# A change to a kernel

A Trainium2 kernel in raw Bass. Each change is traced through the code before it is run; then its result is given, and at the end why.

## The inputs

From the reference program:

~~~python
kernel_name = 'mk_adaln_ffn_d1_seqx_r4_e3c43f'
~~~

The reference program's inputs, by name, type and shape:

~~~text
x: float32 [16, 256, 512]
cond_2048: float32 [16, 512]
L0_cond_W_emb: float32 [512, 1024]
L0_cond_b_emb: float32 [1024]
L0_cond_g_norm: float32 [512]
L0_cond_W_qkv: float32 [512, 1536]
L0_cond_g_q: float32 [32]
L0_cond_g_k: float32 [32]
L0_cond_W_out: float32 [512, 512]
L0_ffn_w_fc: float32 [2048, 512]
L0_ffn_w_proj: float32 [512, 2048]
~~~

## The kernel

This version passes the check below. Parts that the changes do not touch are left out, as marked.

~~~python
from contextlib import ExitStack
import concourse.bass as bass
from concourse import mybir
F32 = mybir.dt.float32
F16 = mybir.dt.float16
BF16 = mybir.dt.bfloat16
ACT = mybir.ActivationFunctionType
ALU = mybir.AluOpType
AX = mybir.AxisListType.X
P = 128
B, N, D = 16, 256, 512
HEADS = 16
DH = D // HEADS
F = 4 * D
TT = N // P
KT = D // P
FT = F // P
HPG = P // DH
GROUPS = HEADS // HPG
# ... lines 20 to 25 left out
STACK_ROWS = MROW + 1
ROW_COPIES = 4
LO_Q, HI_Q, HI_K, LO_K = range(4)
# ... lines 29 to 40 left out
BEHIND = 2
# ... lines 42 to 91 left out
def place(h):
    return h % HPG * GROUPS + h // HPG
def nth(b, per, k):
    return b * per + k
# ... lines 96 to 103 left out
def first(b):
    return isinstance(b, int) and b == 0
# ... lines 106 to 119 left out
def held(b):
    return isinstance(b, int) and b == 1
def square_at(b):
    return FIRST_SQUARE_AT if first(b) else SECOND_SQUARE_AT if held(b) else SQUARE_AT
# ... lines 124 to 131 left out
def norm_at(b):
    return FIRST_NORM_AT if first(b) else SECOND_NORM_AT if held(b) else NORM_AT
def turn_uses(i):
    _, ffn, att, qkv, pre = stages(i)
# ... lines 136 to 147 left out
def adaln_ffn_kernel(nc, x, xT, condT, w_emb, b_emb, g_norm, g_qk, w_qkv, w_out, w_fcT, w_projT, out):
    with ExitStack() as ctx:
# ... lines 150 to 153 left out
        def sem(name):
            return ctx.enter_context(nc.semaphore(name))
# ... lines 156 to 161 left out
        ident = sb("ident", [P, P])
# ... lines 163 to 185 left out
        xT_sb = sb("xT_sb", [P, KT, N])
# ... lines 187 to 191 left out
        rx = sb("rx", [P, TT])
        rx_row = nc.dram_tensor("rx_row", (P, TT), F32).ap()
        rx_all = sb("rx_all", [P, N])
        xn_hi = sb("xn_hi", [P, KT, N], F16)
        xn_lo = sb("xn_lo", [P, KT, N], F16)
# ... lines 197 to 200 left out
        qkT = sb("qkT", [P, GROUPS, 4, N], F16)
        stk = sb("stk", [P, HEADS, 2, N], F16)
# ... lines 203 to 205 left out
        mrow = sb("mrow", [P, N], F16)
        p_hi = sb("p_hi", [P, BEHIND + 1, TT, N], F16)
        p_lo = sb("p_lo", [P, BEHIND + 1, TT, N], F16)
        rden = sb("rden", [P, TT, HPG])
        o_sb = sb("o_sb", [P, 2, TT, P])
        oT_hi = sb("oT_hi", [P, GROUPS, N], F16)
        oT_lo = sb("oT_lo", [P, GROUPS, N], F16)
# ... lines 213 to 218 left out
        yT_hi = sb("yT_hi", [P, KT, N], F16)
        yT_lo = sb("yT_lo", [P, KT, N], F16)
# ... lines 221 to 224 left out
        accf = sb("accf", [P, 2, N])
        st = sb("st", [P, 2, TT])
        st_sum = sb("st_sum", [P, 2 * TT])
        st2 = sb("st2", [P, TT])
        var2 = sb("var2", [P, TT])
        rs2 = sb("rs2", [P, TT])
        c1 = sb("c1", [P, TT])
        c2 = sb("c2", [P, TT])
        c12 = sb("c12", [P, 1])
        neg_c2 = sb("neg_c2", [P, 1])
        res = sb("res", [P, D])
        u = xT_sb
        emb_raw = stk[:, :, :, :].rearrange("p h a n -> p (h a n)").bitcast(F32)
        fc_raw = fc_t[:, :, :].rearrange("p k n -> p (k n)").bitcast(F32)
        hs_raw = hs[:, :, :, :].rearrange("p a u n -> p (a u n)").bitcast(F32)
        proj_raw = proj_t[:, :, :].rearrange("p k n -> p (k n)").bitcast(F32)
        hg_raw = hg[:, :, :].rearrange("p u n -> p (u n)")
        hq_raw = hq[:, :, :].rearrange("p u n -> p (u n)")
        wq_raw = [fc_raw[:, 0:F], fc_raw[:, F:2 * F], hs_raw[:, 0:F]]
        wo_raw = fc_raw[:, 0:F]
        ffn_raw = [[proj_raw[:, 0:F], proj_raw[:, F:2 * F], hs_raw[:, F:2 * F], hg_raw[:, 0:F]],
                   [hq_raw[:, 0:F], hq_raw[:, F:2 * F], hs_raw[:, 0:F], hg_raw[:, F:2 * F]]]
        QB = [bank("QA"), bank("QB")]
        T = bank("T")
        FB = [bank("F0"), bank("F1")]
        SB = [bank("SA"), bank("SB")]
        PV = bank("PV")
        MB = [[FB[1], PV, QB[0], QB[1]]] * 2 + [[SB[0], PV, QB[0], QB[1]]] * 2
        MB_FIRST = [[FB[1], PV, QB[0], QB[1]], [FB[0], T, SB[0], SB[1]]] * 2
        ld_cond = sem("ld_cond")
        ld_const = sem("ld_const")
        ld_gqk = sem("ld_gqk")
        ld_emb = [sem(f"ld_emb{k}") for k in range(KT)]
        ld_wq = [sem(f"ld_wq{w}") for w in range(3)]
        ld_wo = sem("ld_wo")
        ld_fc = [sem(f"ld_fc{k}") for k in range(4)]
        ld_proj = [sem(f"ld_proj{k}") for k in range(4)]
        ld_xT = sem("ld_xT")
        ld_xtok = sem("ld_xtok")
# ... lines 264 to 269 stand in the diff
        st_out = sem("st_out")
        c_id = sem("c_id")
        c_row = sem("c_row")
        c_ones16 = sem("c_ones16")
        c_pool = sem("c_pool")
        emb_done = sem("emb_done")
        emb_copied = sem("emb_copied")
        emb_turned = sem("emb_turned")
        s_bemb = sem("s_bemb")
        s_mod = sem("s_mod")
        s_gk = sem("s_gk")
        ld_ones = sem("ld_ones")
        wq_h = sem("wq_h")
        wq_l = sem("wq_l")
        fc_round = sem("fc_round")
        proj_round = sem("proj_round")
        wo_i = sem("wo_i")
        wo_h = sem("wo_h")
        s_abs = sem("s_abs")
        s_tot = sem("s_tot")
        s_gam = sem("s_gam")
        s_thr = sem("s_thr")
        s_cut = sem("s_cut")
        s_fcut = sem("s_fcut")
        s_sign = sem("s_sign")
        s_cs = sem("s_cs")
        y_done = sem("y_done")
        fc_done = sem("fc_done")
        proj_done = sem("proj_done")
        max_done = sem("max_done")
        s_done = sem("s_done")
        pv_done = sem("pv_done")
        qk_done = sem("qk_done")
        vproj_done = sem("vproj_done")
        turned = sem("turned")
        ssx_r = sem("ssx_r")
# ... lines 306 to 322 left out
        max_r = sem("max_r")
# ... lines 324 to 327 left out
        u_r = sem("u_r")
# ... lines 329 to 342 left out
        unturned = sem("unturned")
        rs1_r = sem("rs1_r")
        rx_r = sem("rx_r")
# ... lines 346 to 360 left out
        def wait_scaled(engine, b):
            if early(b):
                engine.wait_ge(unturned, turn(b - 2, ("rms", 0)) + 1)
            else:
                engine.wait_ge(u_r, nth(b, KT, KT) - 1)
        def piece_bank(b, n):
            if held(b) and n == 2:
                return FB[1]
            return SB[n - 2] if first(b) and n >= 2 else QB[n % 2]
        def maxima_bank(b, g, j):
            return (MB_FIRST if first(b) else MB)[g][j]
        def score_banks(b):
            return SB + QB if last(b) else SB
        def score_bank(b, h):
            if first(b) and h in (2, 3):
# ... lines 376 to 378 left out
        def score_before(b, h):
            return h - 4 if first(b) and h < 6 else h - len(score_banks(b))
        def proj_bank(b, t, cols):
            return QB[0] if last(b) and t == 0 and cols == HALVES[1] else FB[t]
        def y_bank(b, t):
            return (PV if last(b) else FB[1]) if t else T
        def residue(b):
            return xtok if last(b) else xres
        def ternary_rows(w, k):
            return fc_t[:, k, :] if w == 0 else proj_t[:, 4 * k:4 * k + 4, :].rearrange("p k n -> p (k n)")
        def nothing():
            pass
        C_POOL = 7
        block = ctx.enter_context(nc.Block())
        @block.sync
        def _(sp):
            for k in range(KT):
                sp.dma_start(emb_raw[:, k * 2 * D:(k + 1) * 2 * D], w_emb.rearrange("(p k) n -> k p n", k=KT)[k]
                             ).then_inc(ld_emb[k], 16)
                if k == 0:
                    sp.dma_start(cond_sb[:, :, :], condT.rearrange("(p k) b -> p k b", k=KT)).then_inc(ld_cond, 16)
            for dst, src in ((bemb_sb[:, :], b_emb), (gn_sb[:, :], g_norm)):
                sp.dma_start(dst, src).then_inc(ld_const, 16)
            def fc_weights(ks):
                for k in ks:
                    sp.dma_start(ffn_raw[0][k], w_fcT[k * P:(k + 1) * P, :]).then_inc(ld_fc[k], 16)
            def proj_weights(ks):
                for k in ks:
                    if k == 2:
                        sp.wait_ge(wq_l, WQ_LOW_DONE[2])
                    sp.dma_start(ffn_raw[1][k].rearrange("p (k n) -> p k n", k=KT),
                                 w_projT[k * KT * P:(k + 1) * KT * P, :].rearrange("(k p) n -> p k n", p=P)
                                 ).then_inc(ld_proj[k], 16)
            def input_tokens(b):
                if live(b - 1):
                    sp.wait_ge(ssx_r, nth(b - 1, TT, TT))
                sp.dma_start(xtok[:, :, :], x_t[b]).then_inc(ld_xtok, 16)
            def store_rms(b):
# ... lines 417 to 423 stand in the diff
                sp.dma_start(stk[MROW:MROW + 1, :, 0, :], mrow[0:HEADS, :]).then_inc(dma_m, 16)
            def iteration(i):
                late, ffn, att, qkv, pre = stages(i)
                if pre is not None and not (isinstance(i, int) and i == 0):
                    input_tokens(pre)
                if isinstance(i, int) and i == -1:
                    fc_weights((0, 1))
                if pre is not None:
                    if live(pre - 1):
                        sp.wait_ge(xlo_r, nth(pre - 1, KT, KT))
                    sp.dma_start(xT_sb[:, :, :], xT[pre]).then_inc(ld_xT, 16)
                if isinstance(i, int) and i == -1:
                    fc_weights((2, 3))
                    sp.wait_ge(wq_l, 1)
                    sp.dma_start(wo_raw.rearrange("p (k n) -> p k n", k=KT),
                                 w_out.rearrange("(k p) n -> p k n", p=P)).then_inc(ld_wo, 16)
                    proj_weights(PROJ_ABS_ORDER)
                if pre is not None and not early(pre) and not held(pre) and not held(qkv):
                    store_rms(pre)
                if att is not None and not first(att):
                    maxima_row(i, att)
                if pre is not None and not early(pre) and not held(pre) and not held(qkv):
                    spread_rms(pre)
                if last(ffn):
                    sp.wait_ge(ssx_r, nth(ffn, TT, TT))
                    sp.dma_start(xtok[:, :, :], x_t[ffn]).then_inc(ld_last, 16)
                if late is not None:
                    if last(late):
                        sp.wait_ge(out_r, nth(late, TT, 1))
                        sp.dma_start(out_t[late][:, 1:2, :], residue(late)[:, 1:2, :]).then_inc(st_out, 16)
                        for n, cols in enumerate(HALVES):
                            sp.wait_ge(out_r, nth(late, TT, 2 + n))
                            sp.dma_start(out_t[late][:, 0:1, cols], residue(late)[:, 0:1, cols]).then_inc(st_out, 16)
                    else:
                        sp.wait_ge(out_r, nth(late, TT, TT))
                        sp.dma_start(out_t[late], xres[:, :, :]).then_inc(st_out, 16)
                if ffn is not None and not last(ffn):
# ... lines 461 to 469 stand in the diff
                    if att is not None:
                        sp.wait_ge(s_done, nth(att, HEADS, HEADS))
# ... lines 472 to 479 stand in the diff
                        for c, lead in ((1, LO_Q), (2, HI_Q)):
                            sp.dma_start(stk[DH * c:DH * c + DH, dst, :, :], qkT[src, :, lead:lead + 3:2, :]
                                         ).then_inc(dma_stk[j], 16)
                if held(pre):
                    sp.wait_ge(dma_m, nth(pre - 1, 16, 16))
                    input_tokens(pre + 1)
            iteration(-2)
            for w in range(3):
                sp.dma_start(wq_raw[w].rearrange("p (k n) -> p k n", k=KT),
                             w_qkv[:, w * D:(w + 1) * D].rearrange("(k p) n -> p k n", p=P)).then_inc(ld_wq[w], 16)
            sp.dma_start(gqk_sb[:, :], g_qk).then_inc(ld_gqk, 16)
            sp.wait_ge(emb_done, 1)
            sp.wait_ge(c_row, 1)
            sp.dma_start(stk[MROW:STACK_ROWS, :, 1, :], mrow[0:HEADS, :]).then_inc(ld_ones, 16)
            iteration(-1)
            for i in range(B + 2):
                iteration(i)
            sp.wait_ge(st_out, nth(B - 1, 16, 48))
        @block.gpsimd
        def _(pool):
            pool.memset(ones16[:, :], 1.0).then_inc(c_ones16, 1)
            pool.memset(ident[:, :], 0.0).then_inc(c_id, 1)
            pool.memset(mrow[0:HEADS, :], 1.0).then_inc(c_row, 1)
            pool.wait_ge(c_id, 1)
            pool.affine_select(out=ident[:, :], in_=ident[:, :], compare_op=ALU.not_equal, fill=1.0, base=0,
                               pattern=[[-1, P]], channel_multiplier=1).then_inc(c_pool, 1)
            pool.memset(ones[:, :], 1.0).then_inc(c_pool, 1)
            pool.memset(half[:, :], -0.5).then_inc(c_pool, 1)
            pool.memset(magic[:, :], MAGIC).then_inc(c_pool, 1)
            pool.memset(unmagic[:, :], -MAGIC).then_inc(c_pool, 1)
            pool.memset(sq[:, :, :, DH:DH + 1], EPS * QKV_SCALE ** 2).then_inc(c_pool, 1)
            pool.memset(v_hi[:, :, :, DH:VW], 1.0).then_inc(c_pool, 1)
            pool.wait_ge(c_pool, C_POOL)
            def first_weights():
                pool.wait_ge(rqk_r, 4)
                pool.wait_ge(rx_r, 2)
                pool.wait_ge(ld_wo, 16)
                for k in range(KT):
                    blk = wo_raw[:, k * D + k * P:k * D + (k + 1) * P]
                    pool.tensor_tensor(blk, blk, ident[:, :], ALU.add).then_inc(wo_i, 1)
# ... lines 520 to 527 left out
            def iteration(i):
# ... lines 529 to 534 left out
                def rms(b):
                    pool.wait_ge(msx_r, nth(b, 1, 1))
                    pool.tensor_tensor(rx[:, :], msx[:, :], half[:, 0:TT], ALU.pow).then_inc(rx_r, 1)
# ... lines 538 to 589 left out
        def _(pe):
            def keep_busy(bank, count):
                for _ in range(count):
                    pe.matmul(bank[:, :], ones16[:, :], ones16[:, 0:1].to_broadcast([P, 512]), start=True, stop=True)
# ... lines 594 to 598 left out
            for k in range(KT):
                pe.wait_ge(ld_emb[k], 16)
                for n in range(2):
                    mm = pe.matmul(FB[n][0:B, :], cond_sb[:, k, :], w_emb_sb[:, k, n * D:(n + 1) * D],
                                   start=(k == 0), stop=(k == KT - 1))
            mm.then_inc(emb_done, 1)
            keep_busy(SB[0], 4)
            pe.wait_ge(emb_copied, 2)
            for m in range(2 * KT):
                mm = pe.transpose(PV[:, m * B:(m + 1) * B], xn1[0:B, m // KT, m % KT * P:(m % KT + 1) * P],
                                  ident[0:B, 0:B])
            mm.then_inc(emb_turned, 1)
# ... lines 611 to 614 left out
            def column_sums(c):
                pe.wait_ge(s_sign, SIGNS.index((1, c)) + 1)
                for k in range(4 * c, 4 * c + 4):
                    mm = pe.matmul(FB[0][:, :], ones16[:, :], proj_t[:, k, :], start=(k == 0), stop=(k == FT - 1))
                if c == 3:
                    mm.then_inc(s_cs, 1)
            def split_mm(dst, x_hi, x_lo, w_hi, w_lo, first, last):
                pe.matmul(dst, x_hi, w_hi, start=first, stop=False)
# ... lines 623 to 628 left out
            def first_pieces(n):
# ... lines 630 to 632 left out
                def low_input():
                    for k in range(KT):
                        pe.wait_ge(xlo_r, k + 1)
                        mm = pe.matmul(dst, xn_lo[:, k, rows], wq_hi[:, k, cols], start=False,
                                       stop=(n == 0 and k == KT - 1))
                    return mm
                def low_weight():
                    pe.wait_ge(wq_l, WQ_LOW_DONE[w] - w)
                    for k in range(KT):
                        if k == KT // 2:
                            pe.wait_ge(wq_l, WQ_LOW_DONE[w])
                        mm = pe.matmul(dst, xn_hi[:, k, rows], wq_lo[:, k, cols], start=False,
                                       stop=(n == 1 and k == KT - 1))
                    return mm
                if n == 0:
                    keep_busy(SB[0], 4)
                    for done in (1, KT - 1):
                        pe.wait_ge(u_r, done)
# ... lines 651 to 661 left out
            def iteration(i):
# ... lines 663 to 667 left out
                def value_proj(t, k):
                    if k == 0 and first(qkv):
                        pe.wait_ge(wq_l, WQ_LOW_DONE[2])
                    if k == 0:
                        pe.wait_ge(qkn_r, nth(qkv, 4, (1 if first(qkv) else 3) + t))
                    mm = qkv_mm(QB[t][:, :], t, 2, k)
                    if k == KT - 1:
                        mm.then_inc(vproj_done, 1)
                def second(b, t, e, cols=slice(0, D)):
# ... lines 677 to 679 left out
                    for k in range(2 * e, 2 * e + 2):
                        col = (k % 2) * N + t * P
# ... lines 682 to 684 left out
                        mm = pe.matmul(dst, hs[:, 1, k // 2, col:col + P], proj_t[:, k, cols],
                                       start=False, stop=(k == FT - 1))
                    if e == UNITS - 1:
                        mm.then_inc(proj_done, 1)
                def y_turn(t):
# ... lines 690 to 692 left out
                    elif att is not None:
                        pe.wait_ge(max_r, nth(att, HEADS, HPG + 1))
                    else:
                        pe.wait_ge(o_r, nth(ffn, GROUPS, GROUPS))
                    for k in range(KT):
                        mm = pe.transpose(y_bank(ffn, t)[:, k * P:(k + 1) * P], xn1[:, t, k * P:(k + 1) * P], ident[:, :])
                    mm.then_inc(turned, 1)
                def group_max(g):
# ... lines 701 to 709 left out
                    elif not first(att):
                        pe.wait_ge(max_r, nth(att, HEADS, HPG * g))
# ... lines 712 to 715 left out
                    else:
                        pe.wait_ge(max_r, HPG * (g - 1))
                    if g == 2 and ffn is not None:
                        pe.wait_ge(xn1_r, nth(ffn, TT, 1))
                    for t in range(TT):
                        for j in range(HPG):
                            rows = slice(DH * j, DH * j + DH)
                            mm = pe.matmul(maxima_bank(att, g, j)[:, t * N:(t + 1) * N], qkT[rows, g, HI_Q, t * P:(t + 1) * P],
                                           qkT[rows, g, HI_K, :], start=True, stop=True)
                    mm.then_inc(max_done, 1)
                def scores(h):
                    if h < GROUPS:
                        pe.wait_ge(dma_stk[h], nth(att, 16 * ROW_COPIES, 16 * ROW_COPIES))
                    if h == 0:
                        pe.wait_ge(dma_m, nth(att, 16, 16))
                        if isinstance(att, int) and att == 0:
                            pe.wait_ge(ld_ones, 16)
                    if first(att) and h == 3:
                        pe.wait_ge(s_gam, 2)
                    used = score_before(att, h)
                    if used < 0:
                        pe.wait_ge(max_r, nth(att, HEADS, HEADS))
                    else:
                        pe.wait_ge(plo_r, nth(att, HEADS, used + 1))
                    for t in range(TT):
                        mm = pe.matmul(score_bank(att, h)[:, t * N:(t + 1) * N], stk[0:STACK_ROWS, place(h), 1, t * P:(t + 1) * P],
                                       stk[0:STACK_ROWS, place(h), 0, :], start=True, stop=True)
                    mm.then_inc(s_done, 1)
                def values(h):
                    g, j = h // HPG, h % HPG
                    pe.wait_ge(plo_r, nth(att, HEADS, h + 1))
                    if h == 0:
                        pe.wait_ge(vlo_r, nth(att, TT, TT))
                    if j == 0 and (g > 0 or live(att - 1)):
                        pe.wait_ge(o_r, nth(att, GROUPS, g) if g else nth(att - 1, GROUPS, GROUPS))
                    for t in range(TT):
                        dst = PV[:, (t * HPG + j) * VW:(t * HPG + j + 1) * VW]
                        for k in range(TT):
                            ph = p_hi[:, h % (BEHIND + 1), k, t * P:(t + 1) * P]
                            pe.matmul(dst, ph, v_hi[:, k, h, :], start=(k == 0), stop=False)
                            pe.matmul(dst[:, 0:DH], ph, v_lo[:, k, h, :], start=False, stop=False)
                            mm = pe.matmul(dst, p_lo[:, h % (BEHIND + 1), k, t * P:(t + 1) * P], v_hi[:, k, h, :],
                                           start=False, stop=(k == TT - 1))
                    mm.then_inc(pv_done, 1)
# ... lines 760 to 765 stand in the diff
                def between(item):
                    kind, n, c = item
                    if kind == "qkv" and qkv is not None:
                        t, w = PIECES[n]
                        if n == 0 and held(qkv):
                            pe.wait_ge(xlo_r, nth(qkv, KT, c + 1))
                        elif n == 0 and c == 0 and not first(qkv):
                            pe.wait_ge(xlo_r, nth(qkv, KT, KT))
                        if c == 0:
                            if first(qkv) and n < 2:
                                pass
                            elif first(qkv):
                                pe.wait_ge(wq_l, WQ_LOW_DONE[w])
                            elif held(qkv) and n == 2:
                                pe.wait_ge(s_gam, 2)
                            elif n >= 2:
                                pe.wait_ge(qkn_r, nth(qkv, 4, n - 1))
                            elif att is not None:
                                pe.wait_ge(max_r, nth(att, HEADS, HEADS))
                        if first(qkv) and n < 2:
                            if c == 0:
                                first_pieces(n)
                        else:
                            mm = qkv_mm(piece_bank(qkv, n)[:, :], t, w, c)
                            if c == KT - 1:
                                mm.then_inc(qk_done, 1)
                    if kind == "proj" and ffn is not None:
                        if last(ffn) and n == 0:
                            for cols in HALVES:
                                second(ffn, n, c, cols)
                        else:
                            second(ffn, n, c)
                    if kind == "v" and qkv is not None:
                        value_proj(n, c)
                if ffn is not None:
# ... lines 801 to 804 left out
                    for t, k in sorted(steps) if att is None else steps:
# ... lines 806 to 811 left out
                        mm = split_mm(SB[t][:, :], oT_hi[:, k, t * P:(t + 1) * P], oT_lo[:, k, t * P:(t + 1) * P],
                                      wo_hi[:, k, :], wo_lo[:, k, :], k == 0, k == KT - 1)
                        if k == KT - 1:
                            mm.then_inc(y_done, 1)
# ... lines 816 to 829 left out
                def up(n, cols):
                    for m in range(2):
                        dst = FB[(n + 1) % 2][:, m * N + cols.start:m * N + cols.stop]
                        for k in range(KT):
                            w = fc_t[:, k, (2 * n + m) * P:(2 * n + m + 1) * P]
                            pe.matmul(dst, w, yT_hi[:, k, cols], start=(k == 0), stop=False)
                            mm = pe.matmul(dst, w, yT_lo[:, k, cols], start=False, stop=(k == KT - 1))
                    return mm
                def up_high_first(n, t):
                    cols = slice(t * P, (t + 1) * P)
                    pe.wait_ge(yhi_r, nth(ffn, TT, t + 1))
                    for m in range(2):
                        dst = FB[(n + 1) % 2][:, m * N + cols.start:m * N + cols.stop]
# ... lines 843 to 847 left out
                        for k in range(KT):
                            mm = pe.matmul(dst, fc_t[:, k, (2 * n + m) * P:(2 * n + m + 1) * P], yT_lo[:, k, cols],
                                           start=False, stop=(k == KT - 1))
                    return mm
                late_units(0)
                if ffn is not None:
                    y_turn(0)
                if att is not None:
                    group_max(1)
                late_units(1)
                if last(ffn):
                    pe.wait_ge(res_r, nth(late, TT, 1))
                    up_high_first(0, 0)
                if ffn is not None:
                    y_turn(1)
                late_units(2)
                if last(ffn):
                    pe.wait_ge(res_r, nth(late, TT, 2))
                    up(1, slice(0, P))
                if att is not None:
                    group_max(2)
                for n in range(UNITS):
                    if ffn is not None:
                        if n == 0 and not last(ffn):
                            pe.wait_ge(unturned, turn(i, ("y", 1)) + 1)
                        if first(ffn) and n == 0:
                            pe.wait_ge(s_fcut, 2)
                            pe.wait_ge(s_sign, 2)
                        if first(ffn) and n == 1:
                            pe.wait_ge(s_cs, 2)
                        if n >= 2:
                            pe.wait_ge(gelu_r, nth(ffn, UNITS, n - 1))
                        elif late is not None:
                            pe.wait_ge(res_r, nth(late, TT, n + 1))
                        if last(ffn) and n == 0:
                            up_high_first(0, 1).then_inc(fc_done, 1)
                        else:
                            up(n, slice(P if last(ffn) and n < 2 else 0, N)).then_inc(fc_done, 1)
# ... lines 886 to 891 stand in the diff
                            mm = pe.transpose(T[0:HEADS, t * P:(t + 1) * P], rowmax[:, t, :], ident[:, :])
                        mm.then_inc(turned, 1)
                        if isinstance(i, int) and i == 0:
                            weight_sums(1)
                            keep_busy(PV, 6)
                if not first(att):
                    for item in QKV[0]:
                        between(item)
                for h in range(HEADS):
                    if att is not None:
                        if first(att):
                            if h == 0:
                                for ahead in range(4):
                                    scores(ahead)
                            elif h > 3:
                                scores(h)
                        elif not last(att):
                            scores(h)
                        else:
                            if h == 0:
                                scores(0)
                                scores(1)
                            if h + 2 < HEADS:
                                scores(h + 2)
                    for item in filler(i, h):
                        between(item)
                    if att is not None and h >= BEHIND:
                        values(h - BEHIND)
                    if last(att) and h == HEADS - 1:
                        keep_busy(SB[0], 2)
                    if isinstance(i, int) and i == -1 and h == FIRST_V_AT:
                        weight_sums(0)
                    kind, n = turn_at(i).get(h, (None, 0))
                    if kind == "piece" and qkv is not None:
                        pe.wait_ge(qkn_r, nth(qkv, 4, n + 1))
                        open_turn(("piece", n))
                        for k in range(KT):
                            mm = pe.transpose(T[:, k * P:(k + 1) * P], qkn[:, n % 2, k * P:(k + 1) * P], ident[:, :])
                        mm.then_inc(turned, 1)
                    if kind == "rms" and pre is not None and early(pre):
                        pe.wait_ge(rx_r, nth(pre, 1, 1))
                        open_turn(("rms", 0))
                        for t in range(TT):
                            mm = pe.matmul(T[:, t * P:(t + 1) * P], rx[:, t:t + 1].to_broadcast([P, P]),
                                           ident[:, :], start=True, stop=True)
                        mm.then_inc(turned, 1)
                    if kind == "heads" and att is not None:
                        heads_turn(n)
                    if kind == "stats" and ffn is not None:
                        pe.wait_ge(fold_r, nth(ffn, 1, 1))
                        open_turn(("stats", 0))
                        for s in range(2):
                            for t in range(TT):
                                mm = pe.transpose(T[:, (s * TT + t) * P:(s * TT + t + 1) * P],
                                                  accf[:, s, t * P:(t + 1) * P], ident[:, :])
                        mm.then_inc(turned, 1)
                for item in END:
                    if isinstance(item, tuple):
                        if not first(qkv):
                            between(item)
                    elif att is not None:
                        values(item)
                if last(att):
                    for item in LAST_END:
                        between(item)
                if att is not None:
                    heads_turn(GROUPS - 1)
            run(iteration, nothing, nothing, nothing)
        @block.scalar
        def _(act):
            def qkv_weights(ws):
                for w in ws:
                    act.wait_ge(ld_wq[w], 16)
                    act.activation(wq_hi[:, :, w * D:(w + 1) * D], wq_raw[w].rearrange("p (k n) -> p k n", k=KT),
                                   ACT.Identity, scale=WQ_SCALE).then_inc(wq_h, 1)
            def magnitudes(w, k):
                done = 4 * w + (PROJ_ABS_ORDER.index(k) if w else k)
                act.wait_ge((ld_fc, ld_proj)[w][k], 16)
                if done:
                    act.wait_ge(s_abs, done)
                act.activation(acc[:, :, :].rearrange("p s n -> p (s n)").bitcast(BF16), ffn_raw[w][k], ACT.Abs,
                               accum_out=parts[:, w, k:k + 1]).then_inc(s_abs, 1)
            def signs(w, k):
                if w:
                    act.wait_ge(proj_round, k + 1)
                else:
                    act.wait_ge(fc_round, POOL_ROUNDS.index(k) + 1)
                if w:
                    act.wait_ge(s_fcut, k // 2 + 1)
                act.activation(ternary_rows(w, k), ffn_raw[w][k], ACT.Sign, bias=unmagic[:, 0:1]).then_inc(s_sign, 1)
            def input_hi(b):
# ... lines 983 to 990 stand in the diff
                act.wait_ge(ld_xtok, nth(b, 16, 16))
                if live(b - 1):
                    act.wait_ge(msx_r, nth(b - 1, 1, 1))
                for t in range(TT):
                    if t or live(b - 1):
                        act.wait_ge(ssx_r, nth(b, TT, t) if t else nth(b - 1, TT, TT))
                    act.activation(junk[:, :], xtok[:, t, :], ACT.Square, accum_out=ssx[:, t:t + 1]
                                   ).then_inc(ssx_r, 1)
            def iteration(i):
                late, ffn, att, qkv, pre = stages(i)
                if qkv is not None and not held(qkv) and not first(ffn):
                    input_hi(qkv)
                if isinstance(i, int) and i == -1:
                    qkv_weights((1, 2))
                if first(ffn):
                    signs(1, 2)
                    signs(1, 3)
                def normed(t):
                    act.wait_ge(nb1_r, nth(ffn, TT, t + 1))
                    act.activation(xn1[:, t, :], SB[t][:, :], ACT.Identity, bias=nb1[:, t:t + 1],
                                   scale=rs1[:, t:t + 1]).then_inc(xn1_r, 1)
                def y_hi(t):
                    act.wait_ge(turned, turn(i, ("y", t)) + 1)
                    if live(ffn - 1) and t == 0:
                        act.wait_ge(fc_done, nth(ffn - 1, UNITS, UNITS))
                    act.activation(yT_hi[:, :, t * P:(t + 1) * P], y_bank(ffn, t)[:, :].rearrange("p (k n) -> p k n", k=KT),
                                   ACT.Copy).then_inc(yhi_r, 1)
                if last(ffn):
                    normed(0)
                    y_hi(0)
                    normed(1)
                    y_hi(1)
                elif ffn is not None:
                    normed(0)
                    normed(1)
                    y_hi(0)
                    y_hi(1)
                if first(ffn):
# ... lines 1029 to 1035 left out
                if first(ffn):
                    act.preload_act_table(ACT.Gelu)
                if pre is not None and not held(pre) and not held(qkv):
                    input_squares(pre)
                if first(att):
# ... lines 1041 to 1045 left out
                if ffn is not None and not first(ffn):
# ... lines 1047 to 1064 left out
                for h in range(HEADS):
# ... lines 1066 to 1091 left out
                    if held(pre) and h == 0 or held(qkv) and h == 1:
# ... lines 1093 to 1095 left out
                    if first(qkv) and h == FIRST_V_AT:
# ... lines 1097 to 1102 left out
                    if kind == "piece" and qkv is not None:
                        t, w = PIECES[n]
                        act.wait_ge(turned, turn(i, ("piece", n)) + 1)
                        if n == 1 and first(qkv):
                            act.wait_ge(s_gk, 1)
                        if n == 0 and live(qkv - 1):
                            for j in range(HPG):
                                act.wait_ge(dma_stk[j], nth(qkv - 1, 16 * ROW_COPIES, 16 * ROW_COPIES))
                        act.activation(qkT[:, :, (HI_Q, HI_K)[w], t * P:(t + 1) * P], T[:, :].rearrange("p (k n) -> p k n", k=KT),
# ... lines 1112 to 1116 left out
                if qkv is not None and not first(qkv):
# ... lines 1118 to 1120 left out
                if qkv is not None and not first(qkv):
# ... lines 1122 to 1135 left out
            def heads_hi(i, att, g):
# ... lines 1137 to 1139 left out
                act.activation(oT_hi[:, g, :], T[:, 0:N], ACT.Copy).then_inc(ohi_r, 1)
# ... lines 1141 to 1143 left out
        def _(dve):
# ... lines 1145 to 1209 left out
            def row_max(att, k):
                g, j = k // HPG, k % HPG
# ... lines 1212 to 1214 left out
                dve.tensor_reduce(rowmax[:, :, col:col + 1].rearrange("p t o -> p (t o)"),
                                  maxima_bank(att, g, j)[:, :].rearrange("p (t n) -> p t n", t=TT), AX, ALU.max
                                  ).then_inc(max_r, 1)
# ... lines 1218 to 1242 left out
            def heads_out(att, g):
                dve.wait_ge(pv_done, nth(att, HEADS, HPG * (g + 1)))
                pv = PV[:, 0:TT * HPG * VW].rearrange("p (t j w) -> p t j w", t=TT, j=HPG)
# ... lines 1246 to 1249 left out
                dve.tensor_tensor(o_sb[:, g % 2, :, :].rearrange("p t (j d) -> p t j d", j=HPG), pv[:, :, :, 0:DH],
                                  rden[:, :, :].unsqueeze(3).to_broadcast([P, TT, HPG, DH]), ALU.mult
                                  ).then_inc(o_r, 1)
            def heads_lo(att, g):
                dve.wait_ge(ohi_r, nth(att, GROUPS, g + 1))
                dve.tensor_tensor(oT_lo[:, g, :], T[:, 0:N], oT_hi[:, g, :], ALU.subtract).then_inc(unturned, 1)
            def result(b, t):
# ... lines 1257 to 1261 left out
                if first(b):
# ... lines 1263 to 1267 left out
                if t and last(b):
                    dve.wait_ge(ld_last, 16)
                elif t:
                    dve.wait_ge(ld_xres, nth(b, 16, 16))
                dve.scalar_tensor_tensor(residue(b)[:, t, :], res[:, :], c2[:, t:t + 1], residue(b)[:, t, :],
                                         ALU.mult, ALU.add).then_inc(out_r, 1)
            def last_result(b):
                dve.wait_ge(c_r, nth(b, 2, 2))
                dve.tensor_tensor(c12[:, :], c1[:, 0:1], c2[:, 0:1], ALU.mult).then_inc(c12_r, 1)
                dve.tensor_scalar(neg_c2[:, :], c2[:, 0:1], -1.0, None, ALU.mult).then_inc(c12_r, 1)
                dve.wait_ge(c12_r, 2)
                dve.scalar_tensor_tensor(residue(b)[:, 0, :], colsum[:, :], c12[:, 0:1], residue(b)[:, 0, :],
                                         ALU.mult, ALU.add).then_inc(c12_r, 1)
                dve.wait_ge(c12_r, 3)
                for n, cols in enumerate(HALVES):
                    dve.wait_ge(proj_done, nth(b, TT, 2 + n))
                    dve.scalar_tensor_tensor(residue(b)[:, 0, cols], proj_bank(b, 0, cols)[:, cols], neg_c2[:, 0:1],
                                             residue(b)[:, 0, cols], ALU.mult, ALU.add).then_inc(out_r, 1)
            def add_squares(b, n):
                dve.wait_ge(hsq_r, nth(b, UNITS, n + 1))
                if n > 1:
                    dve.wait_ge(sumq_r, nth(b, UNITS - 1, n - 1))
                else:
                    dve.wait_ge(fold_r, nth(b - 1, 1, 1))
                dve.tensor_tensor(acc[:, 1, :], hq[:, 0, :] if n == 1 else acc[:, 1, :], hq[:, n, :], ALU.add
                                  ).then_inc(sumq_r, 1)
            def input_shift(b):
                if live(b - 1):
                    dve.wait_ge(xlo_r, nth(b - 1, KT, KT))
                dve.tensor_scalar(cur_s[:, :], mod_s[:, :, bass.ds(b, 1)].rearrange("p k o -> p (k o)"),
                                  XQ_SCALE, None, ALU.mult).then_inc(cur_s_r, 1)
            def input_gain(b):
                if live(b - 1):
                    wait_scaled(dve, b - 1)
                dve.tensor_scalar(cur_a[:, :], mod_a[:, :, bass.ds(b, 1)].rearrange("p k o -> p (k o)"),
# ... lines 1303 to 1310 stand in the diff
                dve.scalar_tensor_tensor(by_t, by_t, cur_a[:, k:k + 1], rx_by_t, ALU.mult, ALU.mult).then_inc(u_r, 1)
            def iteration(i):
                late, ffn, att, qkv, pre = stages(i)
                if qkv is not None and not first(qkv) and not held(qkv):
                    input_shift(qkv)
                if pre is not None and not held(qkv):
                    input_gain(pre)
                def maxes(ks):
                    if att is not None:
                        for k in ks:
                            row_max(att, k)
                maxes((0, 1))
                if ffn is not None:
                    norm_stats(ffn, 0)
                maxes((2,))
                if ffn is not None:
                    norm_bias(ffn, 0)
                    norm_stats(ffn, 1)
                maxes((3,))
                if ffn is not None:
                    norm_bias(ffn, 1)
                maxes((4, 5))
                if ffn is not None:
                    y_lo(i, ffn, 0)
                maxes((6,))
                if last(ffn):
                    result(late, 0)
                if ffn is not None:
                    y_lo(i, ffn, 1)
                maxes((7,))
                if last(late):
                    last_result(late)
                elif late is not None and not last(ffn):
                    result(late, 0)
                if late is not None and last(ffn):
                    residual(late, 0)
                for n in range(UNITS):
# ... lines 1348 to 1353 left out
                    if n == MAX_TURN_UNIT and att is not None:
# ... lines 1355 to 1359 left out
                        dve.tensor_scalar(mrow[0:HEADS, :], T[0:HEADS, 0:N], -1.0, None, ALU.mult
                                          ).then_inc(unturned, 1)
                    if n == MAX_TURN_UNIT and held(qkv):
# ... lines 1363 to 1374 left out
                    if n == MSX_UNIT and pre is not None and not first(pre) and not held(pre) and not held(qkv):
# ... lines 1376 to 1378 left out
                for h in range(HEADS):
                    if att is not None and h % HPG == BEHIND - 1 and h > HPG:
                        heads_out(att, h // HPG - 1)
# ... lines 1382 to 1394 left out
                    if held(pre) and h == FIRST_MSX_AT or held(qkv) and h == SECOND_MSX_AT:
                        mean_square(pre)
                    if held(qkv) and h == 0:
# ... lines 1398 to 1413 left out
                    if qkv is not None and h in norm_at(qkv):
                        n = norm_at(qkv)[h]
                        dve.wait_ge(rqk_r, nth(qkv, 4, n + 1))
                        dve.tensor_tensor(qkn[:, n % 2, :].rearrange("p (h d) -> p h d", h=HEADS),
                                          piece_bank(qkv, n)[:, :].rearrange("p (h d) -> p h d", h=HEADS),
                                          rqk[:, n % 2, :].unsqueeze(2).to_broadcast([P, HEADS, DH]), ALU.mult
                                          ).then_inc(qkn_r, 1)
                    if first(qkv) and h == FIRST_V_AT:
# ... lines 1422 to 1426 left out
                    if kind == "piece" and qkv is not None:
                        t, w = PIECES[n]
                        dve.wait_ge(qkhi_r, nth(qkv, 4, n + 1))
                        src = T[:, :].rearrange("p (k n) -> p k n", k=KT)
# ... lines 1431 to 1436 left out
                    if kind == "rms" and pre is not None and early(pre):
# ... lines 1438 to 1441 left out
                        for k in range(KT):
                            dve.scalar_tensor_tensor(u[:, k, :], xT_sb[:, k, :], cur_a[:, k:k + 1], T[:, 0:N],
                                                     ALU.mult, ALU.mult).then_inc(u_r if k < KT - 1 else unturned, 1)
                    if kind == "stats" and ffn is not None:
# ... lines 1446 to 1448 left out
                        dve.tensor_reduce(st_sum[:, :], T[:, :].rearrange("p (c n) -> p c n", n=P), AX, ALU.add
# ... lines 1450 to 1458 left out
                    if h == FOLD_AT and ffn is not None:
                        dve.wait_ge(sumh_r, nth(ffn, UNITS - 1, UNITS - 1))
                        dve.wait_ge(sumq_r, nth(ffn, UNITS - 1, UNITS - 1))
                        dve.tensor_tensor(accf[:, :, :], acc[:, :, 0:N], acc[:, :, N:2 * N], ALU.add
                                          ).then_inc(fold_r, 1)
                    if pre is not None and not early(pre) and not held(pre) and h in scale_at(i):
# ... lines 1465 to 1480 left out
                if qkv is not None and not first(qkv):
# ... lines 1482 to 1484 left out
                if qkv is not None and not first(qkv):
                    value_lo(qkv, 1)
            run(iteration, nothing, nothing, last_weights)
def kernel(x, cond_2048, L0_cond_W_emb, L0_cond_b_emb, L0_cond_g_norm, L0_cond_W_qkv, L0_cond_g_q, L0_cond_g_k,
# ... lines 1489 to 1493 left out
    def columns(v):
        return np.asarray(v).reshape(-1, P).T
    inputs = {
        "x": x,
        "xT": x.transpose(0, 2, 1).reshape(B, KT, P, N).transpose(0, 2, 1, 3),
        "condT": np.asarray(cond_2048).T,
# ... lines 1500 to 1502 left out
        "g_qk": np.stack([np.tile(np.asarray(g), HPG) for g in (L0_cond_g_q, L0_cond_g_k)], axis=1),
        "w_qkv": np.asarray(L0_cond_W_qkv),
        "w_out": np.asarray(L0_cond_W_out),
        "w_fcT": np.asarray(L0_ffn_w_fc).T,
        "w_projT": np.asarray(L0_ffn_w_proj).T,
# ... lines 1508 to 1512 left out
    out = nc.dram_tensor("out", (B, N, D), F32, kind="ExternalOutput").ap()
# ... lines 1514 to 1516 left out
~~~

## The check

Each version is built for the chip and then run in the instruction-level simulator with its race detector on. The run must end, and the outputs must be finite and agree with the reference within bounds. A version can fail by a data race, a semaphore race, a deadlock, NaN or inf, wrong values, a read of memory that it has not written, or a refusal by the build. The simulator fills memory that was never written with NaN and refuses most reads of bytes that still belong to an earlier tile.

## Change 1, to the kernel above

~~~diff
--- before.py
+++ after.py
@@ -264,6 +264,7 @@
         ld_xres = sem("ld_xres")
         ld_row = sem("ld_row")
         ld_all = sem("ld_all")
+        rx_turned = sem("rx_turned")
         ld_last = sem("ld_last")
         dma_m = sem("dma_m")
         dma_stk = [sem(f"dma_stk{j}") for j in range(HPG)]
@@ -417,7 +418,7 @@
                 sp.wait_ge(rx_r, nth(b, 1, 1))
                 sp.dma_start(rx_row, rx[:, :]).then_inc(ld_row, 16)
             def spread_rms(b):
-                sp.wait_ge(ld_row, nth(b, 16, 0))
+                sp.wait_ge(ld_row, nth(b - 1, 16, 0))
                 sp.dma_start(rx_all[:, :], rx_row.rearrange("p t -> (p t)").partition_broadcast(P)).then_inc(ld_all, 16)
             def maxima_row(i, att):
                 sp.wait_ge(unturned, turn(i, ("max", 0)) + 1)
@@ -461,9 +462,8 @@
                     if live(ffn - 1):
                         sp.wait_ge(st_out, nth(ffn - 1, 16, 16))
                     sp.dma_start(xres[:, :, :], x_t[ffn]).then_inc(ld_xres, 16)
-                if held(pre) or held(qkv):
+                if held(qkv):
                     store_rms(pre)
-                if held(qkv):
                     spread_rms(pre)
                 if qkv is not None:
                     sp.wait_ge(unturned, turn(i, ("piece", 3)) + 1)
@@ -472,8 +472,6 @@
                     else:
                         sp.wait_ge(emb_done, 1)
                     for j in range(HPG):
-                        if held(pre) and j == HPG - 1:
-                            spread_rms(pre)
                         src, dst = slice(DH * j, DH * j + DH), slice(GROUPS * j, GROUPS * j + GROUPS)
                         for w in range(2):
                             sp.dma_start(stk[0:DH, dst, w, :], qkT[src, :, HI_Q + w, :]).then_inc(dma_stk[j], 16)
@@ -760,6 +758,8 @@
                 def heads_turn(g):
                     pe.wait_ge(o_r, nth(att, GROUPS, g + 1))
                     open_turn(("heads", g))
+                    if first(att) and g == 0:
+                        pe.wait_ge(u_r, nth(qkv, KT, KT) - 1)
                     for t in range(TT):
                         mm = pe.transpose(T[:, t * P:(t + 1) * P], o_sb[:, g % 2, t, :], ident[:, :])
                     mm.then_inc(turned, 1)
@@ -886,6 +886,13 @@
                     if att is not None and n == 2:
                         group_max(3)
                     if n == MAX_TURN_UNIT and att is not None:
+                        if held(qkv):
+                            pe.wait_ge(rx_r, nth(qkv, 1, 1))
+                            pe.wait_ge(max_r, nth(att, HEADS, HEADS - 2))
+                            for t in range(TT):
+                                mm = pe.matmul(T[:, N + t * P:N + (t + 1) * P], rx[:, t:t + 1].to_broadcast([P, P]),
+                                               ident[:, :], start=True, stop=True)
+                            mm.then_inc(rx_turned, 1)
                         pe.wait_ge(max_r, nth(att, HEADS, HEADS))
                         open_turn(("max", 0))
                         for t in range(TT):
@@ -983,8 +990,11 @@
                 act.wait_ge(cur_s_r, nth(b, 1, 1))
                 if live(b - 1):
                     act.wait_ge(vproj_done, nth(b - 1, TT, TT))
-                wait_scaled(act, b)
+                if not held(b):
+                    wait_scaled(act, b)
                 for k in range(KT):
+                    if held(b):
+                        act.wait_ge(u_r, nth(b, KT, k + 1) - 1)
                     act.activation(xn_hi[:, k, :], u[:, k, :], ACT.Identity, bias=cur_s[:, k:k + 1]
                                    ).then_inc(xhi_r, 1)
             def input_squares(b):
@@ -1303,8 +1313,13 @@
                                   XQ_SCALE, None, ALU.mult).then_inc(cur_a_r, 1)
             def scale_input(b, k):
                 rx_by_t = rx_all[:, :].rearrange("q (p t) -> q t p", t=TT)
+                if held(b):
+                    rx_by_t = T[:, N:2 * N].rearrange("q (t p) -> q t p", t=TT)
                 if k == 0:
-                    dve.wait_ge(ld_all, nth(b, 16, 0))
+                    if held(b):
+                        dve.wait_ge(rx_turned, 1)
+                    else:
+                        dve.wait_ge(ld_all, nth(b - 1, 16, 0))
                     dve.wait_ge(cur_a_r, nth(b, 1, 1))
                     dve.wait_ge(ld_xT, nth(b, 16, 16))
                 by_t = xT_sb[:, k, :].rearrange("q (t p) -> q t p", t=TT)
~~~

### Trace

1. Diff, hunk by hunk.
- New semaphore `rx_turned`.
- `spread_rms` waits on `ld_row` at `nth(b - 1, 16, 0)`.
- SP: `store_rms(pre)` for `held(pre)` goes; `held(qkv)` keeps store and spread.
- SP: the `held(pre)` spread inside the `j` loop goes (`rx_all`, `ld_all`).
- PE `heads_turn`: for `first(att)`, `g == 0`, a wait on `u_r`.
- PE at `MAX_TURN_UNIT`: two matmuls from `rx` into `T[:, N:2N]`, with waits on `rx_r` and `max_r`, and an increment of `rx_turned`.
- ACT `input_hi`: per-k `u_r` waits for batch 1.
- DVE `scale_input`: batch 1 reads `T[:, N:2N]` and waits `rx_turned`; the others wait `ld_all` at `nth(b - 1, 16, 0)`.

2. Stage numbering. SP runs -2, -1, then 0 to B+1. `iteration(-1)` has qkv = 0, pre = 1; iteration 0 has att = 0, qkv = 1, pre = 2, no ffn. So `held(pre)` is i = -1 and `held(qkv)` is i = 0, which is also `first(att)`. `held` demands an int, so the new branches are emitted once.

3. `ld_row` and `ld_all` counts. Batch 0 is early and never used them. Batch 1 now does not either. Batch 2 stores first: `ld_row` = 16, and the wait is (2-1)*16+0 = 16. Spread gives `ld_all` = 16, and DVE waits 16. Batch 3 waits 32 and 32; batch 15 waits 224. Each threshold equals the full count, which the Trainium skill's DMA page requires for landed data. Counts agree.

4. Waits lost with the removed SP lines: `rx_r` >= 2 and `ld_row` >= 16. What did they protect? Only the DMAs that went with them. `input_tokens(2)` keeps its own `ssx_r` wait, and the `xT` load of batch 2 its own `xlo_r` wait of 8.

5. Does Pool overwrite `rx` with batch 2 while PE reads batch 1? `rms(2)` waits `msx_r` at 3, raised by DVE `mean_square(2)` at `held(qkv) and h == SECOND_MSX_AT`, inside the head loop. The DVE scaling of batch 1 waits `rx_turned` >= 1, which is attached to the last matmul. The exact call of `scale_input(1)` is left out; the general call excludes `held(pre)`, and a `held(qkv)` block stands right after the `mrow` write in the unit loop. With the call there, DVE order closes this. Batch 3's overwrite against batch 2's store DMA goes through `ld_all` 16, scaling of batch 2, then `mean_square(3)`, as before.

6. Is `rx` ready for PE? `rx_r` wait is nth(1,1,1) = 2. Pool increments once per batch; batch 1's mean square is at `held(pre) and h == FIRST_MSX_AT`, i = -1. Pool's `first_weights` waits the same 2. No cycle: nothing there needs iteration 0.

7. Is bank T free for the two matmuls? `MB_FIRST` gives groups 1 and 3 the banks `[FB[0], T, SB[0], SB[1]]`. The last T maximum is g = 3, j = 1, k = 13, so `max_r` reaches 14 when it is done; the wait is nth(0,16,14) = 14. Calls printed run in ascending k; those inside the unit loop are left out. While DVE then reduces k = 14 and 15 it reads SB[0] and SB[1], other banks. `group_max(3)` at n == 2 comes before on PE, since the later wait for 16 needs it. Earlier turns' readers were cleared before group 1 wrote T.

8. Do the max transposes harm columns 256 to 511? They write `T[0:HEADS, t*P...]`, columns 0 to 255. The PSUM page says a `first_mm` clears bits over the bank and leaves data, and nothing accumulates here. The two halves are disjoint.

9. Bank collision: can DVE read the T half while PE writes the max transposes? After `rx_turned` PE goes on writing T. DVE's `mrow` instruction reads those transposes, so it must follow `turned`, and the `held(qkv)` block is printed after it. DVE reads of `T[:, N:2N]` there come after both sets of PE writes. Had the scaling stood before this point it would also deadlock on `rx_turned`, since `max_r` 16 needs DVE; the printed position of the block argues against it.

10. Next PE writes to T. In iteration 0: no stats (no ffn), no rms (batch 2 is not early), pieces and heads. `heads_turn(0)` now waits `u_r` at 4+4-1 = 7. Batch 0 raises `u_r` three times (its fourth goes to `unturned`), batch 1 four times: 7 exactly, after the last T read. Piece 0 needs `qkn_r` >= 5, so all projection steps, which wait `xlo_r` up to 8, made from scaled input; chained behind all four scalings. `score_bank` for h = 2, 3 is partly left out; h = 3 waits `s_gam`, as piece 2 in FB[1] does, which fits the F banks. `keep_busy(PV, 6)` uses PV. The banks of `weight_sums(1)` are not printed.

11. Does the `heads_turn` wait deadlock? DVE's batch 1 scaling needs `rx_turned` from PE's unit loop, `cur_a_r` = 2 from `input_gain(1)` at i = -1, and `ld_xT` = 32, issued at i = -1. All precede the head loop on PE. `open_turn` before the wait only consumes earlier `unturned` counts. The wait resolves.

12. ACT waits for batch 1: k = 0 waits 4+1-1 = 4, the first increment of batch 1; k = 3 waits 7. Each slice `u[:, k, :]` is written before its own increment, while DVE works on a different k. These are weaker than the former single wait at 7, so no new cycle. Does anything else in `input_hi` rely on 7? `cur_s_r` and `vproj_done` waits remain.

13. Values. matmul is lhsT.T @ rhs: out[m, n] = sum over p of rx[p, t] * ident[p, n] = rx[n, t]. So column N + t*P + n holds rx[n, t] on every partition. The view `q (t p) -> q t p` over 256 columns gives t = 2, p = 128, like `by_t`. The old view of `rx_all` held rx[p, t] at the same [t, p]. The early batch uses the same matmul form.

14. Legality. `scalar_tensor_tensor` has one PSUM tensor input, and `by_t` and the pointer scalar are in SBUF; the Vector engine allows one tensor input from PSUM. fp32 output of 128 columns at offset 256 stays in the 2 KiB bank (2 * 128 * 4 + 1024 = 2048). `rx_turned` adds one semaphore; the declarations span roughly a hundred lines plus short lists, under the 256 on the core, of which some are reserved.

15. Weighing. No fault is found on the printed lines. The riskiest access is the long-lived `T[:, N:2N]`, read by DVE while PE moves on; it is closed by `pe.wait_ge(u_r, nth(qkv, KT, KT) - 1)` in `heads_turn`, and at its start by `max_r` at `HEADS - 2`. The remaining doubt is the unseen call site of `scale_input(1)`. The forecast is a pass.

Verdict before the run: it passes the check (chance of passing: 84 in 100).

### Result

The version passed the check. It also gave the right result on a Trainium2 chip.

## Why change 1 passed

A near version failed with a data race:

~~~text
PsumBankConflict: PSUM bank conflict (core 0): DVE READ(T) and the earlier PE WRITE(T) both use PSUM bank 2, partitions 0-31, and nothing orders them: the earlier instruction is PE instruction #168 and engine DVE is only synchronized with PE instructions through #166.
Prior Instruction I-1753 :  PE Matmult out=[dt.float32@T_set+384:[[512, 128], [1, 128]]] in=[dt.float32@ident_set:[[128, 128], [1, 128]], dt.float32@rx_set+1:[[2, 128], [0, 128]]] start_tensor_calc=True stop_tensor_calc=True is_transpose=True tile_size=(128, 128) tile_position=(0, 0)  update:S[rx_turned]++1
[cut]
~~~

From that version to this one:

~~~diff
--- before.py
+++ after.py
@@ -887,4 +887,11 @@
                         group_max(3)
                     if n == MAX_TURN_UNIT and att is not None:
+                        if held(qkv):
+                            pe.wait_ge(rx_r, nth(qkv, 1, 1))
+                            pe.wait_ge(max_r, nth(att, HEADS, HEADS - 2))
+                            for t in range(TT):
+                                mm = pe.matmul(T[:, N + t * P:N + (t + 1) * P], rx[:, t:t + 1].to_broadcast([P, P]),
+                                               ident[:, :], start=True, stop=True)
+                            mm.then_inc(rx_turned, 1)
                         pe.wait_ge(max_r, nth(att, HEADS, HEADS))
                         open_turn(("max", 0))
@@ -892,9 +899,4 @@
                             mm = pe.transpose(T[0:HEADS, t * P:(t + 1) * P], rowmax[:, t, :], ident[:, :])
                         mm.then_inc(turned, 1)
-                        if held(qkv):
-                            pe.wait_ge(rx_r, nth(qkv, 1, 1))
-                            for t in range(TT):
-                                mm = pe.transpose(T[:, N + t * P:N + (t + 1) * P], rx[:, t:t + 1].broadcast_to((P, P)), ident[:, :])
-                            mm.then_inc(rx_turned, 1)
                         if isinstance(i, int) and i == 0:
                             weight_sums(1)
~~~

The weak place is bank T during iteration 0. PE puts batch 1's `rx` rows in `T[:, N:2 * N]` and the transposed row maxima in `T[0:HEADS, t * P:(t + 1) * P]`. DVE then reads `T[0:HEADS, 0:N]` into `mrow`.

In the near version the maxima came first and raised `turned`, and the two `rx` writes followed. The message has DVE synchronized only through PE #166, with the write at `T_set+384` as #168. The DVE read is likely the `mrow` one, since it falls on partitions 0-31 and needs only `turned`. Disjoint columns did not help: the PSUM page makes a collision a matter of bank and 32-partition quadrant, and the message applies it.

Here the `rx` matmuls stand before `open_turn(("max", 0))` and the transposes. The TensorE page says matmuls complete in program order, so `mm.then_inc(turned, 1)` covers all four writes.

Moving them earlier exposes them to the row maxima. `pe.wait_ge(max_r, nth(att, HEADS, HEADS - 2))` waits for 14, and k = 13 is the last maximum in T; k = 14 and 15 read SB[0] and SB[1]. At the far end, `heads_turn(0)` waits for `u_r` 7, after DVE's four scalings.

The trace in hindsight. The forecast was right. Step 9, with step 7, decided it: DVE's read follows both sets of PE writes, and 14 frees T.

Step 9 has one false aside: scaling before the `mrow` point "would also deadlock on `rx_turned`, since `max_r` 16 needs DVE". `rx_turned` needs only `rx_r` 2 and `max_r` 14, so after row maximum k = 13 it would be met. Scaling placed between the last row maximum and the `mrow` read would instead read T while the transposes may be writing it (not run).

Steps 5, 9 and 15 rest on the unprinted call of `scale_input(1)`, step 9 also on the unprinted wait before `mrow`, and step 10 partly on the unprinted score and `weight_sums(1)` banks. The pass settles these for the simulator, and the chip's result was right as well.

To carry over. When an added matmul shares a PSUM bank and quadrant with a result another engine is about to read, check that it is issued before the instruction whose increment releases that reader, or that one of the two waits for the other, and that the bank's earlier readers have finished; disjoint columns do not separate the engines.
